# A change to a kernel

A Trainium2 kernel in raw Bass. Each change is traced through the code before it is run; then its result is given, and at the end why.

## The inputs

From the reference program:

~~~python
kernel_name = 'mk_early_fusion_d1_tok_img768_r4_2a2ab4'
~~~

The reference program's inputs, by name, type and shape:

~~~text
x: float32 [32, 3, 96, 96]
txt: float32 [32, 128, 192]
L0_tok_ln1_g: float32 [768]
L0_tok_ln1_b: float32 [768]
L0_tok_W_lin: float32 [768, 192]
L0_tok_b_lin: float32 [192]
L0_tok_ln2_g: float32 [192]
L0_tok_ln2_b: float32 [192]
L0_tok_pos_embedding: float32 [1, 37, 192]
L0_tok_cls_token: float32 [1, 1, 192]
L0_attn_Wq: float32 [192, 192]
L0_attn_bq: float32 [192]
L0_attn_Wk: float32 [192, 192]
L0_attn_bk: float32 [192]
L0_attn_Wv: float32 [192, 192]
L0_attn_bv: float32 [192]
L0_ffn_ln1_g: float32 [192]
L0_ffn_ln1_b: float32 [192]
L0_ffn_in_w: float32 [576, 192]
L0_ffn_in_b: float32 [576]
L0_ffn_out_w: float32 [192, 192]
L0_ffn_out_b: float32 [192]
L0_ffn_mlp_w1: float32 [192, 768]
L0_ffn_mlp_b1: float32 [768]
L0_ffn_mlp_w2: float32 [768, 192]
L0_ffn_mlp_b2: float32 [192]
L0_ffn_ln2_g: float32 [192]
L0_ffn_ln2_b: float32 [192]
L0_ffn_gate_w: float32 [4, 192]
L0_ffn_gate_b: float32 [4]
L0_ffn_exp_w1: float32 [4, 192, 768]
L0_ffn_exp_b1: float32 [4, 768]
L0_ffn_exp_w2: float32 [4, 768, 192]
L0_ffn_exp_b2: float32 [4, 192]
~~~

## The kernel

This version passes the check below. Parts that the changes do not touch are left out, as marked.

~~~python
from contextlib import ExitStack
import numpy as np
import concourse.bass as bass
from concourse import mybir
F32 = mybir.dt.float32
F32R = mybir.dt.float32r
ALU = mybir.AluOpType
ACT = mybir.ActivationFunctionType
AX_X = mybir.AxisListType.X
I32 = mybir.dt.int32
P = 128
B = 32
# ... lines 13 to 15 left out
S = NIMG + NTXT
# ... lines 17 to 20 left out
HID = 768
NH = 12
HD = D // NH
NE = 4
NF = NE + 1
PAIRS = B // 2
KP = PD // P
KH = HID // P
# ... lines 29 to 31 left out
TB = 120
TG = 4
GT = TB * TG
GROUPS = B * S // GT
# ... lines 36 to 75 left out
def build_program(nc, a, out):
    ctx = ExitStack()
    def sem(name):
        return ctx.enter_context(nc.semaphore(name))
# ... lines 80 to 85 left out
    PS = ctx.enter_context(nc.psum_tensor("PS", [P, 8, 512], F32))
# ... lines 87 to 90 left out
    b1c = sb(ctx, "b1c", [P, NF, KH])
    g2c = sb(ctx, "g2c", [P, 2])
    b2c = sb(ctx, "b2c", [P, 2])
    gwf = sb(ctx, "gwf", [P, 2, NE])
# ... lines 95 to 146 left out
        at = 0
# ... lines 148 to 162 left out
    rw2 = sb(one, "rw2", [P, NF, KH, D])
# ... lines 164 to 175 left out
    w2r = sb(two, "w2r", [P, NF, KH, 2 * D], F32R)
    b2r = sb(two, "b2r", [P, NF, D], F32R)
    ones = sb(two, "ones", [P, TB], F32R)
    tri = sb(two, "tri", [P, NE, NE])
    earlier = sb(two, "earlier", [TB, TB], F32R)
# ... lines 181 to 188 left out
    sel = sb(two, "sel", [TB, TG * NE], F32R)
# ... lines 190 to 224 left out
    ZF = sb(two, "ZF", [P, 2, GT])
    earlier_f = ZF[0:TB, 0, 0:TB]
# ... lines 227 to 230 left out
    GH0 = sb(two, "GH0", [P, KH, GT], F32R)
    GL0 = sb(two, "GL0", [P, KH, GT], F32R)
# ... lines 233 to 235 left out
    GH1 = sb(two, "GH1", [P, KH, GT], F32R)
    GL1 = sb(two, "GL1", [P, KH, GT], F32R)
    GH, GL = (GH0, GH1), (GL0, GL1)
# ... lines 239 to 248 left out
    dve_step = sem("dve_step")
# ... lines 250 to 309 left out
    zf_ready = sem("zf_ready")
    gate_ps = sem("gate_ps")
    ldiff_ready = sem("ldiff_ready")
    lexp_ready = sem("lexp_ready")
    sel_ready = sem("sel_ready")
    prefix_ps = sem("prefix_ps")
    prefix_read_done = sem("prefix_read_done")
# ... lines 317 to 323 left out
    down_read = sem("down_read")
# ... lines 325 to 345 left out
    HALF = (range(KH // 2), range(KH // 2, KH))
    GATE_AT = 2 * D
    PREFIX_AT = GATE_AT + TG * NE
    def prefix_bank(n):
        return 4 if n < GROUPS - 2 else 7
    def xbuf(i):
        return (i + 1) % 2
# ... lines 353 to 358 left out
    def _(sp):
# ... lines 360 to 395 left out
        def load_raw(f):
            s = raw_in[f]
            w1 = a["mlp_w1"] if f == 0 else a["exp_w1"][f - 1]
            w2 = a["mlp_w2"] if f == 0 else a["exp_w2"][f - 1]
            sp.dma_start(rw1[:, f, 0, :], w1[0:P, :]).then_inc(s, 16)
            for r in range(2):
                sp.dma_start(rw1[64 * r:64 * r + 64, f, 1, :], w1[P:D, :]).then_inc(s, 16)
            sp.dma_start(rw2[:, f, :, :], w2.rearrange("(k p) d -> p k d", p=P)).then_inc(s, 16)
# ... lines 404 to 411 left out
        vec(gwf[:, 0, :], a["gate_wT"][0:P, :])
        for r in range(2):
            vec(gwf[64 * r:64 * r + 64, 1, :], a["gate_wT"][P:D, :])
# ... lines 415 to 473 left out
        for i in range(2, TILES):
# ... lines 475 to 479 left out
            sp.wait_ge(up_ps, (GROUPS + i - 1) * KH)
# ... lines 481 to 485 left out
    def _(pool):
# ... lines 487 to 554 left out
        nc.gpsimd.memset(ZF[64:P, 1, :], 0.0).then_inc(pool_step, 1)
# ... lines 556 to 567 left out
        def lexp(n):
            pool.wait_ge(ldiff_ready, n + 1)
# ... lines 570 to 620 left out
    def _(act):
# ... lines 622 to 632 left out
        def exps(i, u):
# ... lines 634 to 636 left out
            for c in range(3):
                for r in range(2):
                    to = r * (NTXT + 64)
                    last = nc.scalar.activation(PX[:, u % 2, c, to:to + S], PS[:, 2 * (u % 2) + r, c * S:(c + 1) * S], ACT.Exp,
                                                bias=nb[:, u, 3 * r + c:3 * r + c + 1], scale=-1.0)
# ... lines 642 to 670 left out
        def queries(j):
            for m, vs in ((0, (0, 2)), (0, (1, 3)), (2, (4,)), (2, (5,))):
# ... lines 673 to 675 left out
                for v in vs:
                    to = Q[:, v, :].rearrange("p (b q) -> p b q", b=2)[:, :, 0:S]
                    last = nc.scalar.activation(to, PS[:, qk_bank(m), 0:2 * SE].rearrange("p (b q) -> p b q", b=2)[:, :, 0:S], ACT.Identity,
                                                bias=qb[:, v:v + 1], scale=own[:, v % 4:v % 4 + 1])
# ... lines 680 to 750 left out
        nc.scalar.activation(ones[:, :], ident[:, 0:TB], ACT.Copy, scale=0.0, bias=1.0).then_inc(phase_done, 1)
# ... lines 752 to 754 left out
        def scaled(k, to):
            return nc.scalar.activation(to, PS[0:KD[k], k, 0:GT], ACT.Identity, bias=b2c[0:KD[k], k:k + 1], scale=g2c[0:KD[k], k:k + 1])
        def gate_input(n):
            act.wait_ge(zfT_ps, n + 1)
            for k in range(2):
                last = scaled(k, ZF[0:KD[k], k, :])
            last.then_inc(zf_ready, 1)
        def row_high(i):
            at = xbuf(i)
            act.wait_ge(actT_ps, GROUPS + i + 1)
            act.wait_ge(actT_ready, GROUPS + i)
            for k, high in ((0, XH[:, at, :]), (1, XS[0:64, at, :])):
                scaled(k, ZF[0:KD[k], k, :])
                last = scaled(k, high)
            last.then_inc(actT_hi, 1)
        def gelu(base, m, bias):
            act.wait_ge(up_ps, base + m + 1)
            act.wait_ge(hid_ready, base + m + 1)
            nc.scalar.activation(GF[:, m % 3, :], PS[:, 2 + m % 2, 0:GT], ACT.Gelu, bias=bias, scale=1.0).then_inc(gelu_ready, 1)
        def mlp_gelus(n, ms):
            for m in ms:
                gelu(n * KH, m, b1c[:, 0, m:m + 1])
                act.wait_ge(gelu_ready, n * KH + m + 1 + 2)
                copy(GH[0][:, m, :], GF[:, m % 3, :]).then_inc(high_ready, 1)
        def step(n, at):
            mlp_gelus(n, range(KH))
# ... lines 781 to 792 left out
        def turn(i):
            base = (GROUPS + i + 1) * KH
# ... lines 795 to 797 left out
            for m in range(KH):
                gelu(base, m, b1c[:, bass.ds(e + 1, 1), m:m + 1].rearrange("p a b -> p (a b)"))
                if m == KH // 2 - 1 and i < 0:
                    row_high(i + 2)
                if m == KH // 2 - 1 and i == 0:
# ... lines 803 to 808 left out
    def _(dve):
        steps = Steps(dve_step, dve)
        tt, ts, cp = nc.vector.tensor_tensor, nc.vector.tensor_scalar, nc.vector.tensor_copy
        stt = nc.vector.scalar_tensor_tensor
        dve.wait_ge(pool_step, 5)
        steps.link(ts(head_at[:, :], head_at[:, :], 63, None, ALU.bitwise_and))
        steps.link(ts(own[:, :], head_at[:, :], HD, None, ALU.is_lt))
# ... lines 816 to 824 left out
        for k in range(KP):
            ts(wlin[:, k, :], wlin[:, k, :], lnp_g[:, k:k + 1], None, ALU.mult)
        for k in range(2):
            for to, w in ((wqkr, wqk[:, k, :, :]), (wvr, wv[:, k, :])):
                steps.link(ts(to[:, 2 * k], w, fg[:, k:k + 1], None, ALU.mult))
# ... lines 830 to 833 left out
        ts(qb[:, 0:4], own[:, :], qkb[:, 0:1], None, ALU.mult)
        ts(qb[:, 4:6], own[:, 0:2], qkb[:, 2:3], None, ALU.mult)
# ... lines 836 to 841 left out
        def stats(j, k, src, n, wide=False):
# ... lines 843 to 848 left out
            ts(ve[:, k - 1, 0:n], mv[:, k - 1, 0:n, 1], EPS, None, ALU.add).then_inc(var_ready[k - 1], 1)
        def normed(j, k, src, dst, n):
            dve.wait_ge(rstd_ready[k - 1], j + 1)
            for t in range(n):
                last = ts(dst(t), src(t), mv[:, k - 1, t, 0:1], rs[:, k - 1, t:t + 1], ALU.subtract, ALU.mult)
# ... lines 854 to 909 left out
        def keys(j, m):
            dve.wait_ge(qk_ps, j * 3 + (0, 3, 2)[m])
            def part(src, to, at, key, n):
                cols = PS[src, qk_bank(m), 0:2 * SE].rearrange("p (b q) -> p b q", b=2)[:, :, key:key + n]
                return ts(K[to, m - 1, :, at:at + n], cols, qkb[src, m:m + 1], -HEAD_SCALE, ALU.add, ALU.mult)
# ... lines 915 to 1014 left out
        before = steps.base + steps.k
# ... lines 1016 to 1030 left out
        nc.vector.memset(mx[:, 0, 2:3], 0.0).then_inc(down_read, 4)
# ... lines 1032 to 1034 left out
        steps.link(nc.vector.memset(b2r[:, :, :].bitcast(F32), 0.0))
        dve.wait_ge(vec_in, NVEC * 16)
        steps.link(cp(b2r[0:1, :, :], rb2[:, :, :]))
        tt(b2r[32:33, :, :], rb2[:, :, :], b2r[0:1, :, :].bitcast(F32), ALU.subtract)
        w2_low(0)
        dve.wait_ge(pool_step, 11)
        cp(earlier[:, :], earlier_f[:, :])
        cp(tile_i[:, :], plan[:, 0, :])
        cp(tile_rows[:, :], plan[:, 1, :])
        def row_low(i):
            at = xbuf(i)
            dve.wait_ge(actT_hi, GROUPS + i + 1)
            tt(XL[:, at, :], ZF[:, 0, :], XH[:, at, :].bitcast(F32), ALU.subtract)
            tt(XS[64:P, at, :], ZF[0:64, 1, :], XS[0:64, at, :].bitcast(F32), ALU.subtract).then_inc(actT_ready, 1)
        def mlp_hidden(n, ms):
            for m in ms:
                dve.wait_ge(high_ready, n * KH + m + 1)
                tt(GL[0][:, m, :], GF[:, m % 3, :], GH[0][:, m, :].bitcast(F32), ALU.subtract).then_inc(hid_ready, 1)
        def row_hidden(i, at, ms):
            base = (GROUPS + i) * KH
            for m in ms:
                dve.wait_ge(gelu_ready, base + m + 1 + 2)
                steps.link(cp(GH[at][:, m, :], GF[:, m % 3, :]))
                tt(GL[at][:, m, :], GF[:, m % 3, :], GH[at][:, m, :].bitcast(F32), ALU.subtract).then_inc(hid_ready, 1)
        def mlp_sum(n):
# ... lines 1060 to 1067 left out
            cp(flag[:, 0:1], X[:, n % XBUF, 0, 0:1]).then_inc(down_read, 4)
        def mlp_stats(n, ts):
            for t in ts:
                last = nc.vector.bn_stats(st2[:, t, :], X[:, n % XBUF, t, :])
            steps.link(last)
        def mlp_moments():
# ... lines 1074 to 1077 left out
            ts(ve2[:, :], mv2[:, :, 1], EPS, None, ALU.add).then_inc(var2_ready, 1)
        def x2_normed(n):
# ... lines 1080 to 1083 left out
            for t in range(TG):
                last = ts(to[:, t, 0:D], X[:, n % XBUF, t, :], mv2[:, t, 0:1], rs2[:, t:t + 1], ALU.subtract, ALU.mult)
            last.then_inc(z2_ready, 1)
            cp(to[:, :, D + NE].bitcast(I32), token_id[:, n, :])
        def routing(n):
            dve.wait_ge(gate_ps, n + 1)
            steps.link(tt(lg[:, :, :], PS[0:TB, 7, GATE_AT:GATE_AT + TG * NE].rearrange("p (t e) -> p t e", t=TG),
                          gbb[0:TB, :].unsqueeze(1).to_broadcast([TB, TG, NE]), ALU.add))
            steps.link(nc.vector.tensor_reduce(top[:, :], lg[:, :, :], AX_X, ALU.max))
            tt(ldf[:, :, :], lg[:, :, :], top[:, :].unsqueeze(2).to_broadcast([TB, TG, NE]), ALU.subtract).then_inc(ldiff_ready, 1)
# ... lines 1094 to 1101 left out
            ts(sel[:, :], rank[:, :, :].rearrange("p t e -> p (t e)"), float(TOPK), None, ALU.is_lt).then_inc(sel_ready, 1)
# ... lines 1103 to 1110 left out
        def prefix_read(n):
            dve.wait_ge(prefix_ps, n + 1)
            o = PS[0:TB, prefix_bank(n), PREFIX_AT:PREFIX_AT + TG * NE + NE]
            steps.link(tt(pos[:, :, :], o[:, 0:TG * NE].rearrange("p (t e) -> p t e", t=TG),
                          carry[:, :].unsqueeze(1).to_broadcast([TB, TG, NE]), ALU.add))
            tt(carry[:, :], carry[:, :], o[:, TG * NE:TG * NE + NE], ALU.add).then_inc(prefix_read_done, 1)
# ... lines 1117 to 1136 left out
        def assign(lo, n):
# ... lines 1138 to 1147 left out
            ts(plan[:, 1, lo:lo + n], tile_start[:, 0:n], float(LIST_ROWS - GT), None, ALU.min).then_inc(plan_ready, 1)
        def plan_early():
# ... lines 1150 to 1152 left out
            steps.link(ts(ntile[:, :], ahead[:, :], -1.0, None, ALU.mult))
            steps.link(ts(taken[:, :], ntile[:, :], float(EARLY), 0.0, ALU.add, ALU.max))
# ... lines 1155 to 1163 left out
        def step(n):
            later = n > 0
            if later:
# ... lines 1167 to 1169 left out
            if later:
                mlp_stats(n - 1, (2, 3))
            mlp_hidden(n, (1,))
            if later:
                mlp_moments()
            mlp_hidden(n, (2, 3))
            if later:
# ... lines 1177 to 1196 left out
        def row_out(i, ts_of):
# ... lines 1198 to 1201 left out
            for t in ts_of:
                dve.wait_ge(down_ps, (GROUPS + i) * TG + t + 1)
                w = cs[:, i, t:t + 1]
                steps.link(ts(YO[:, at, t, :], PS[0:TB, 4 + t, 0:D], w, None, ALU.mult))
                stt(YO[:, at, t, :], PS[0:TB, 4 + t, D:2 * D], w, YO[:, at, t, :], ALU.mult, ALU.add).then_inc(down_read, 1)
                dve.wait_ge(down_read, (GROUPS + i + 1) * TG + t + 1)
# ... lines 1208 to 1225 left out
        def turn(i):
            n = GROUPS - 2 + i
            if i + 1 < TILES:
                row_hidden(i + 1, (i + 1) % 2, range(KH))
# ... lines 1230 to 1245 left out
    def _(pe):
        def mm(o, l, r, start=True, stop=True):
            return nc.tensor.matmul(o, l, r, start=start, stop=stop)
# ... lines 1249 to 1252 left out
        for m in range(2):
            for k in range(2):
                last = mm(PS[0:KA[m], 0, m * DA:(m + 1) * DA], wqa[0:KD[k], k, P * m:P * m + KA[m]], wka[0:KD[k], k, :], k == 0, k == 1)
        last.then_inc(setup_ps, 1)
        pe.wait_ge(setup_dve, 1)
        for k in range(KP):
            last = mm(PS[:, 2, 0:D], lnp_rep[:, k, :], wlin[:, k, :], k == 0, k == KP - 1)
        last.then_inc(setup_ps, 1)
        for m in range(3):
            for k in range(2):
                mm(PS[:, 3, m:m + 1], wqk[0:KD[k], k, m, :], fb[0:KD[k], k:k + 1], k == 0, k == 1)
        for k in range(2):
            last = mm(PS[:, 4, 0:D], fb_rep[0:KD[k], k, :], wv[0:KD[k], k, :], k == 0, k == 1)
# ... lines 1266 to 1270 left out
        for k in range(2):
            last = mm(PS[:, 6, 0:D], vbT[:, k, :], ow[:, k, :], k == 0, k == 1)
# ... lines 1273 to 1282 left out
        def scores(i, u, first=False):
# ... lines 1284 to 1293 left out
            for c in range(3):
                for half in range(2):
# ... lines 1296 to 1298 left out
                    if t < 2:
                        last = mm(PS[:, bank, col:col + S], q[:, D * t:D * t + P], k[:, t, :])
                    else:
                        for b in range(2):
                            last = mm(PS[64 * b:64 * b + 64, bank, col:col + S], q[:, D * b + P:D * b + D], k[:, b, :])
# ... lines 1304 to 1324 left out
        def patch_tokens(j, core):
# ... lines 1326 to 1328 left out
            for k in range(KP):
                last = mm(PS[:, 6, 0:D], XNT[:, k, :], wlin[:, k, :], k == 0, k == KP - 1)
# ... lines 1331 to 1336 left out
        def lin_y(j):
            pe.wait_ge(xaT_ready, j + 1)
            for m in range(2):
                for k in range(2):
                    last = mm(PS[0:KA[m], 6 + m, 0:2 * S].rearrange("p (b q) -> p b q", b=2), AT[0:KA[k], k, P * m:P * m + KA[m]],
                              XAT[0:KA[k], k, :, 0:S], k == 0, k == 1)
                last.then_inc(lin_y_ps, 1)
        def lin_v(j):
            pe.wait_ge(lin_y_ready, j * 2 + 1)
            for b in range(2):
                for k in range(2):
                    mm(PS[:, 6, b * D:(b + 1) * D], XAT[0:KA[k], k, b, 0:P], wva[0:KA[k], k, :], k == 0, k == 1)
            pe.wait_ge(lin_y_ready, j * 2 + 2)
            for k in range(2):
                for b in range(2):
                    last = mm(PS[64 * b:64 * b + 64, 7, 0:D], XAT[0:KA[k], k, b, P:D], wva[0:KA[k], k, :], k == 0, k == 1)
            last.then_inc(lin_v_ps, 1)
        def lin_m(j):
            pe.wait_ge(lin_v_ready, j + 1)
            for b in range(2):
                for k in range(2):
                    last = mm(PS[:, 6, b * S:(b + 1) * S], XAT[0:KA[k], k, b, 0:P], YB[0:KA[k], k, b, :], k == 0, k == 1)
            last.then_inc(lin_m_ps, 1)
            for k in range(2):
                for b in range(2):
                    last = mm(PS[64 * b:64 * b + 64, 7, 0:S], XAT[0:KA[k], k, b, P:D], YB[0:KA[k], k, b, :], k == 0, k == 1)
            last.then_inc(lin_m_ps, 1)
        def lin_tokens(j, b):
# ... lines 1365 to 1367 left out
            mm(o, MT[:, b, q], VL[:, b, :], True, False)
            mm(o, MI[64 * b:64 * b + NIMG, q], VL[64 * b:64 * b + NIMG, 2, :], False, True)
            if b == 1:
                q = slice(P, D)
                image_out = [PS[64 * c:64 * c + 64, 6 + c, D:2 * D] for c in range(2)]
                for c in range(2):
                    mm(image_out[c], MT[:, c, q], VL[:, c, :], True, False)
                for c in range(2):
                    own = slice(64 * c, 64 * c + NIMG)
                    last = mm(image_out[c], MI[own, q], VL[own, 2, :], False, True)
# ... lines 1378 to 1383 left out
        def split_product(o, ws, cols, weights_stay, first_of=None):
            zh, zl, zs = (cols(t) for t in (ZH, ZL, ZS))
            parts = ((ws[:, 0], zh), (ws[:, 1], zh), (ws[:, 0], zl), (ws[:, 2], zs), (ws[:, 3], zs))
            for n, (w, z) in enumerate(parts):
                if n == 2 and first_of is not None:
                    pe.wait_ge(zT_ready, first_of + 1)
                last = mm(o, *((w, z) if weights_stay else (z, w)), n == 0, n == 4)
            return last
        def queries_keys(j, ms):
            for m in ms:
# ... lines 1394 to 1406 left out
        def contexts_T(i, b):
# ... lines 1408 to 1411 left out
            for c in range(3):
# ... lines 1413 to 1417 left out
                for k in range(2):
                    for j in range(4):
                        half, r = j // 2, j % 2
                        last = mm(PS[32 * j:32 * j + 32, bank, col:col + S], VX[:, k, b, 4 * c + j, :],
# ... lines 1422 to 1435 left out
            last.then_inc(cnT_ps, 1)
        def project(i):
            pe.wait_ge(cnT_ready, i + 1)
            for t in range(3):
                o = PS[:, 3, t * D:(t + 1) * D] if t < 2 else PS[:, 4, 0:D]
                for k in range(2):
                    last = mm(o, CNT[:, k, P * t:P * t + P], ow[:, k, :], k == 0, k == 1)
            last.then_inc(proj_ps, 1)
        def body(i, lin=True, patch=True, core=True, first=False):
            if core:
                scores(i, 0)
            if lin:
                patch_tokens(i + 1, core)
            if core:
                scores(i, 1, first)
                transpose_probs(i, 0, 1)
                values(i, lin)
                scores(i, 2)
                transpose_probs(i, 2, 3)
                scores(i, 3)
            if lin:
                tokens_T(i + 1, core)
            if core:
                transpose_probs(i, 4, 5)
            if lin:
                lin_y(i + 1)
            if core:
                transpose_probs(i, 6)
                scores(i, 4)
                transpose_probs(i, 7)
            if lin:
                lin_v(i + 1)
            if core:
                transpose_probs(i, 8)
                scores(i, 5)
                transpose_probs(i, 9)
            if lin:
                lin_m(i + 1)
            if core:
                transpose_probs(i, 10, 11)
            if lin:
                lin_tokens(i + 1, 0)
            if core:
                transpose_probs(i, 12)
            if lin:
                lin_tokens(i + 1, 1)
            if core:
                transpose_probs(i, 13, 14)
                contexts_T(i, 0)
                transpose_probs(i, 15, 16, 17)
                contexts_T(i, 1)
            if patch:
                patches_T(i + 2)
            if core:
                contexts(i, 0)
                contexts(i, 1)
            if lin:
                z_T(i + 1, patch)
            if core:
                contexts(i, 2)
                normed_T(i)
            if lin:
                queries_keys(i + 1, (0, 2, 1))
            if core:
                project(i)
        patches_T(0, True)
        body(-1, core=False)
        body(0, first=True)
        with pe.Fori(1, PAIRS - 2) as i:
            body(i)
        body(PAIRS - 2, patch=False)
        body(PAIRS - 1, lin=False, patch=False)
        def transpose_group(x, ps):
            for t in range(TG):
                for k in range(2):
                    last = tr(PS[0:KD[k], k, TB * t:TB * t + TB], x[:, t, P * k:P * k + KD[k]], TB)
            last.then_inc(ps, 1)
        def tokens_in(n):
            pe.wait_ge(x_in[n % XBUF], 16 * (n // XBUF) + 16)
            transpose_group(X[:, n % XBUF, :, :], actT_ps)
# ... lines 1516 to 1522 stand in the diff
                pe.wait_ge(gelu_ready, s * KH + m + 1)
                mm(o, w(0, m), xh, True, False)
                mm(o, w(0, m), xl, False, False)
# ... lines 1526 to 1532 stand in the diff
                for k in range(KH):
                    if t == 0:
# ... lines 1535 to 1564 stand in the diff
            pe.wait_ge(z2_ready, n + 1)
            pe.wait_ge(actT_ready, n + 3)
            transpose_group(R[n % RBUF], zfT_ps)
# ... lines 1568 to 1574 stand in the diff
            if n + 1 < GROUPS:
                tokens_in(n + 1)
            else:
                rows_T(0)
            if n > 2:
                pe.wait_ge(prefix_read_done, n - 2)
            down(n, GH[0], GL[0], mlp_w2, b2r[:, 0, :], (0, 1))
# ... lines 1582 to 1592 stand in the diff
        for n in range(GROUPS):
            step(n, n % 2)
        def turn(i):
            at, last = i % 2, GROUPS - 1
            if i + 1 < TILES:
                w1 = lambda part, m: w1r[:, 2 - at, part, P * m:P * m + P]
                pe.wait_ge(w1_in[1 - at], 16 * ((i + 1) // 2) + 16)
                pe.wait_ge(actT_ready, GROUPS + i + 2)
                up(GROUPS + i + 1, xbuf(i + 1), w1, HALF[0])
                if i < 0:
# ... lines 1603 to 1609 stand in the diff
                if i == 0:
                    pe.wait_ge(plan_ready, 1)
                    pe.wait_ge(w2lo_ready, NF)
                e = pe.value_load(plan[0:1, 0, i:i + 1], min_val=0, max_val=NE - 1)
                w2 = lambda k, n: w2r[:, bass.ds(e + 1, 1), k, 0:n].rearrange("p o c -> p (o c)")
                b2 = b2r[:, bass.ds(e + 1, 1), :].rearrange("p o c -> p (o c)")
                if 0 < i < TILES - 2:
                    rows_T(i + 2)
                if i == 0:
# ... lines 1619 to 1633 stand in the diff
_RENAMED = {
    "txt": "txt", "lnp_g": "L0_tok_ln1_g", "lnp_b": "L0_tok_ln1_b", "W_lin": "L0_tok_W_lin", "b_lin": "L0_tok_b_lin",
    "ln2_g": "L0_tok_ln2_g", "ln2_b": "L0_tok_ln2_b", "pos": "L0_tok_pos_embedding", "cls": "L0_tok_cls_token",
    "Wq": "L0_attn_Wq", "bq": "L0_attn_bq", "Wk": "L0_attn_Wk", "bk": "L0_attn_bk", "bv": "L0_attn_bv",
    "f1_g": "L0_ffn_ln1_g", "f1_b": "L0_ffn_ln1_b", "in_b": "L0_ffn_in_b", "out_b": "L0_ffn_out_b",
    "mlp_w1": "L0_ffn_mlp_w1", "mlp_b1": "L0_ffn_mlp_b1", "mlp_w2": "L0_ffn_mlp_w2", "mlp_b2": "L0_ffn_mlp_b2",
    "f2_g": "L0_ffn_ln2_g", "f2_b": "L0_ffn_ln2_b", "gate_b": "L0_ffn_gate_b",
    "exp_w1": "L0_ffn_exp_w1", "exp_b1": "L0_ffn_exp_b1", "exp_w2": "L0_ffn_exp_w2", "exp_b2": "L0_ffn_exp_b2",
}
_TRANSPOSED = {"WvT": "L0_attn_Wv", "in_wT": "L0_ffn_in_w", "out_wT": "L0_ffn_out_w", "gate_wT": "L0_ffn_gate_w"}
def attention_constants(np_, v):
    f = np_.zeros
    c = {name: f((128,) + shape, np_.float32) for name, shape in SETUP_COLS + CONST_COLS}
    c["wlin"][:] = v["W_lin"].reshape(KP, 128, D).transpose(1, 0, 2)
    c["lnp_g"][:], c["lnp_b"][:] = v["lnp_g"], v["lnp_b"]
    for name, source in (("lin_bias", v["b_lin"]), ("vb", v["in_b"][2 * D:3 * D][V_COLS]), ("ob", v["out_b"])):
        c[name][:] = source
    for b in range(2):
        c["g2m"][64 * b + 1:64 * b + NIMG] = v["ln2_g"]
        c["b2m"][64 * b:64 * b + NIMG] = v["pos"][0, 0:NIMG]
        c["clsb"][64 * b + 1:64 * b + NIMG] = v["ln2_b"]
        c["clsb"][64 * b] = v["cls"].reshape(-1)
    for k in range(2):
        rows, n = slice(128 * k, 128 * k + KD[k]), KD[k]
        for name, w, bias in (("wqa", "Wq", "bq"), ("wka", "Wk", "bk")):
            c[name][0:n, k, 0:D], c[name][0:n, k, D] = v[w][rows], v[bias][rows]
        c["wva"][0:n, k] = v["WvT"][rows]
        for at in range(0, 128, n):
            to = slice(at, at + n)
            c["wv"][to, k] = v["in_wT"][rows, 2 * D:3 * D][:, V_COLS]
            c["fg"][to, k], c["fb"][to, k] = v["f1_g"][rows], v["f1_b"][rows]
            c["wqk"][to, k] = v["in_wT"][rows][:, QK_COLS].reshape(n, 3, 128)
    c["wva"][64, 1] = v["bv"]
    c["qkb"][:] = v["in_b"][QK_COLS].reshape(3, 128).T
    return [np_.ascontiguousarray(np_.concatenate([c[name].reshape(128, -1) for name, _ in cols], axis=1))
            for cols in (SETUP_COLS, CONST_COLS)]
def kernel(**inputs):
    import numpy as _np
    import concourse.bacc as _bacc
    from concourse import mybir as _mybir
    from concourse.bass_utils import run_bass_kernel_spmd as _run
    nc = _bacc.Bacc("TRN2", target_bir_lowering=False, num_devices=1)
    laid = {name: _np.ascontiguousarray(inputs[source]) for name, source in _RENAMED.items()}
    laid |= {name: _np.ascontiguousarray(_np.asarray(inputs[source]).T) for name, source in _TRANSPOSED.items()}
    laid["out_wT"] = _np.ascontiguousarray(laid["out_wT"][V_COLS])
    for name in ("lnp_g", "lnp_b", "mlp_b1"):
        laid[name] = _np.ascontiguousarray(laid[name].reshape(-1, 128).T)
    laid["exp_b1"] = _np.ascontiguousarray(laid["exp_b1"].reshape(4, -1, 128).transpose(2, 0, 1))
    x = _np.asarray(inputs["x"]).reshape(32, 3, 6, 16, 6, 16)
    laid["patches"] = _np.ascontiguousarray(x.transpose(0, 2, 4, 3, 5, 1)).reshape(32, 36, 768)
    laid["setup_const"], laid["attn_const"] = attention_constants(_np, laid)
    for name in ("lnp_g", "lnp_b", "W_lin", "b_lin", "ln2_g", "ln2_b", "pos", "cls", "Wq", "bq", "Wk", "bk", "bv", "f1_g", "f1_b",
                 "in_b", "out_b", "WvT", "in_wT"):
        del laid[name]
    arrays, args = {}, {}
    for name, v in laid.items():
        arrays[f"in_{name}"] = v
        args[name] = nc.dram_tensor(f"in_{name}", v.shape, _mybir.dt.from_np(v.dtype), kind="ExternalInput").ap()
    out = nc.dram_tensor("out", (ROWS + GT, D), _mybir.dt.from_np(_np.dtype("float32")), kind="ExternalOutput").ap()
    build_program(nc, args, out)
    r = _run(nc, [arrays], core_ids=[0])
    return r.results[0]["out"][0:ROWS].reshape(B, S, D)
~~~

## The check

Each version is built for the chip and then run in the instruction-level simulator with its race detector on. The run must end, and the outputs must be finite and agree with the reference within bounds. A version can fail by a data race, a semaphore race, a deadlock, NaN or inf, wrong values, a read of memory that it has not written, or a refusal by the build. The simulator fills memory that was never written with NaN and refuses most reads of bytes that still belong to an earlier tile.

## Change 1, to the kernel above

~~~diff
--- before.py
+++ after.py
@@ -1516,7 +1516,7 @@
         def rows_T(i):
             pe.wait_ge(rows_in[i % 2], 16 * (i // 2) + 16)
             transpose_group(RT[:, i % 2, :, :], actT_ps)
-        def up(s, at, w, ms):
+        def up(s, at, w, ms, gate_of=None):
             xh, xl, xs = XH[:, at, :], XL[:, at, :], XS[:, at, :]
             for m in ms:
                 o = PS[:, 2 + m % 2, 0:GT]
@@ -1526,7 +1526,9 @@
                 mm(o, w(1, m), xh, False, False)
                 mm(o, w(2, m), xs, False, False)
                 mm(o, w(3, m), xs, False, True).then_inc(up_ps, 1)
-        def down(s, gh, gl, w, bias, ts):
+                if gate_of is not None and m >= KH - TG:
+                    gate(gate_of, s - 1, m - KH + TG)
+        def down(s, gh, gl, w, bias, ts, prefix_of=None):
             for t in ts:
                 bank = PS[0:TB, 4 + t, :]
                 pe.wait_ge(down_read, s * TG + t + 1)
@@ -1535,30 +1537,35 @@
                         pe.wait_ge(hid_ready, s * KH + k + 1 + 3)
                     mm(bank[:, 0:2 * D], gh[:, k, TB * t:TB * t + TB], w(k, 2 * D), k == 0, False)
                     mm(bank[:, 0:D], gl[:, k, TB * t:TB * t + TB], w(k, D), False, False)
+                    if prefix_of is not None and k < TG:
+                        prefix(prefix_of, s, k)
                 mm(bank[:, 0:D], ones[:, :], bias, False, True).then_inc(down_ps, 1)
-        def gate(n, s):
-            pe.wait_ge(zf_ready, n + 1)
-            pe.wait_ge(down_read, s * TG + 3 + 1)
-            if n > 0:
-                pe.wait_ge(ldiff_ready, n)
-            for t in range(TG):
-                o = PS[0:TB, 7, GATE_AT + NE * t:GATE_AT + NE * t + NE]
-                for k in range(2):
-                    last = mm(o, ZF[:, k, TB * t:TB * t + TB], gwf[:, k, :], k == 0, k == 1)
-            last.then_inc(gate_ps, 1)
-        def prefix(n, s):
-            pe.wait_ge(sel_ready, n + 1)
-            pe.wait_ge(down_read, s * TG + 3 + 1)
-            if n > 0:
-                pe.wait_ge(prefix_read_done, n)
+        def gate(n, s, t):
+            if t == 0:
+                pe.wait_ge(zf_ready, n + 1)
+                pe.wait_ge(down_read, s * TG + 3 + 1)
+                if n > 0:
+                    pe.wait_ge(ldiff_ready, n)
+            o = PS[0:TB, 7, GATE_AT + NE * t:GATE_AT + NE * t + NE]
+            for k in range(2):
+                last = mm(o, ZF[:, k, TB * t:TB * t + TB], gwf[:, k, :], k == 0, k == 1)
+            if t == TG - 1:
+                last.then_inc(gate_ps, 1)
+        def prefix(n, s, d):
             o, w = PS[0:TB, prefix_bank(n), PREFIX_AT:PREFIX_AT + TG * NE], TG * NE
-            mm(o, earlier[:, :], sel[:, :], True, False)
-            for d in range(1, TG):
+            if d == 0:
+                pe.wait_ge(sel_ready, n + 1)
+                pe.wait_ge(down_read, s * TG + 3 + 1)
+                if n > 0:
+                    pe.wait_ge(prefix_read_done, n)
+                mm(o, earlier[:, :], sel[:, :], True, False)
+            else:
                 mm(o[:, NE * d:w], ones[0:TB, :], sel[:, 0:w - NE * d], False, d == TG - 1)
-            o = PS[0:TB, prefix_bank(n), PREFIX_AT + w:PREFIX_AT + w + NE]
-            for t in range(TG):
-                last = mm(o, ones[0:TB, :], sel[:, NE * t:NE * t + NE], t == 0, t == TG - 1)
-            last.then_inc(prefix_ps, 1)
+            if d == TG - 1:
+                o = PS[0:TB, prefix_bank(n), PREFIX_AT + w:PREFIX_AT + w + NE]
+                for t in range(TG):
+                    last = mm(o, ones[0:TB, :], sel[:, NE * t:NE * t + NE], t == 0, t == TG - 1)
+                last.then_inc(prefix_ps, 1)
         mlp_w1 = lambda part, m: w1r[:, 0, part, P * m:P * m + P]
         mlp_w2 = lambda k, n: w2r[:, 0, k, 0:n]
         def gated_T(n):
@@ -1568,7 +1575,7 @@
         def step(n, at):
             later = n > 0
             pe.wait_ge(actT_ready, n + 1)
-            up(n, at, mlp_w1, range(KH))
+            up(n, at, mlp_w1, range(KH), n - 2 if n > 1 else None)
             if n == 0:
                 pe.wait_ge(w2lo_ready, 1)
                 pe.wait_ge(pool_step, 11)
@@ -1582,11 +1589,9 @@
             if later:
                 gated_T(n - 1)
             down(n, GH[0], GL[0], mlp_w2, b2r[:, 0, :], (2,))
-            if later:
-                gate(n - 1, n)
             if n > 1:
-                prefix(n - 2, n)
-            down(n, GH[0], GL[0], mlp_w2, b2r[:, 0, :], (3,))
+                pe.wait_ge(ldiff_ready, n - 1)
+            down(n, GH[0], GL[0], mlp_w2, b2r[:, 0, :], (3,), n - 2 if n > 1 else None)
         tokens_in(0)
         pe.wait_ge(phase_done, 3)
         pe.wait_ge(w1lo_ready, 1)
@@ -1603,7 +1608,7 @@
                     rows_T(1)
                 if i == 0:
                     gated_T(last)
-                up(GROUPS + i + 1, xbuf(i + 1), w1, HALF[1])
+                up(GROUPS + i + 1, xbuf(i + 1), w1, HALF[1], last - 1 if i < 0 else None)
             if i >= 0:
                 if i == EARLY:
                     pe.wait_ge(plan_ready, 2)
@@ -1619,15 +1624,15 @@
                     pe.wait_ge(prefix_read_done, GROUPS - 2)
                 down(GROUPS + i, GH[at], GL[at], w2, b2, (0, 1, 2))
                 if i == 0:
-                    gate(last, GROUPS)
+                    pe.wait_ge(ldiff_ready, GROUPS - 1)
+                    for t in range(TG):
+                        gate(last, GROUPS, t)
                     rows_T(2)
-                if i < 2:
-                    prefix(last - 1 + i, GROUPS + i)
                 if i == 1:
                     pe.wait_ge(ldiff_ready, GROUPS)
                 if i == 2:
                     pe.wait_ge(prefix_read_done, GROUPS)
-                down(GROUPS + i, GH[at], GL[at], w2, b2, (3,))
+                down(GROUPS + i, GH[at], GL[at], w2, b2, (3,), last - 1 + i if i < 2 else None)
         for i in range(-1, TILES):
             turn(i)
     ctx.close()
~~~

### Trace

1. The hunks in order.
   - `up` gains `gate_of`. After each `m >= KH - TG` it runs `gate(gate_of, s - 1, m - KH + TG)`, which touches bank 7 from column GATE_AT, ZF, zf_ready, down_read, ldiff_ready and gate_ps.
   - `down` gains `prefix_of` and calls `prefix(prefix_of, s, k)` for k < TG, touching bank 4 or 7 at PREFIX_AT, `sel` and prefix_ps.
   - `gate` and `prefix` are cut into four pieces each. Their waits sit only in piece 0 and their increment only in piece 3.
   - `step` passes `n - 2` to `up`, drops gate(n-1) and the whole prefix, and adds a wait `ldiff_ready >= n - 1` before the last `down`.
   - `turn` passes `last - 1` to the HALF[1] `up` when i < 0. For i = 0 it waits `ldiff_ready >= GROUPS - 1` and runs four gate pieces. Its prefixes move into `down`.

2. Piece indices in `step`. KH = 768/128 = 6 and TG = 4, so KH - TG = 2. With `ms = range(KH)`, m = 2, 3, 4, 5 give t = 0, 1, 2, 3. All four pieces run, so the waits and the gate_ps increment are present.

3. Prefix pieces in `down`. k = 0..3 give d = 0..3. Piece 0 writes all 16 columns, pieces 1 to 3 accumulate, and piece 3 also forms the totals and increments prefix_ps.
   - In a step, prefix goes to bank 4 while the surrounding product goes to bank 7, so a start flag in bank 4 does not touch the open bank 7 group.
   - For n >= GROUPS - 2, `prefix_bank` returns 7. That happens in turn(0) and turn(1), inside `down(..., (3,))`, whose `bank` is also 7. There `mm(bank[:, 0:2 * D], ..., k == 0, False)` opens a group and piece 0 then issues start=True in the same bank. The totals loop issues start=True again at `t == 0`, inside k = 3.
   - The Trainium skill's PSUM page says a first matmul clears written bits over the whole 2 KiB bank in the quadrants written. Here both products cover TB = 120 partitions, so all four quadrants are cleared.
   - At k = 0 the group's product is in columns 0 to 2D. Piece 0 clears those bits, so the k = 1 product overwrites the k = 0 product instead of adding. The totals at k = 3 clear again, so k = 4 overwrites the earlier sum. The expert tile's t = 3 rows lose terms in turns 0 and 1. On the chip this is a value fault, found on paper.

4. Is gate(n-2) in `up(n)` ordered with the vector engine's read of bank 7? At n = 2, `gate(0, 1, 0)` waits `down_read >= 1*4 + 3 + 1 = 8`. down_read starts with 4, from the memset of `mx`, and each sum adds 4, so 8 means that the sum for group 0 is finished. `down(1, ..., (3,))` has already waited for 8, so nothing new is learned.
   - The sum for group 1 follows that `down` and is what brings down_read to 12. The removed order, `gate(n-1, n)`, waited for `4n + 4`, so it did cover the previous sum.
   - The other waits are zf_ready >= 1 and, with n = 0, no ldiff wait. In `up(2)`, m = 2 waits `gelu_ready >= 15`. With two counts at the start that means gelu (2, 0), and that gelu's `hid_ready >= base + 1`, with three at the start, means hidden (1, 3).
   - None of these follows the sum for group 1. The body of `mlp_sum` is left out, but its `down_read` increment of 4 closes it, and bank 7 holds its t = 3 product. A tensor write and a vector read of bank 7 therefore appear unordered here, in disjoint columns. The PSUM page says such a pair collides whatever the columns are.

5. Routing read of bank 7 against `down(3)`. Formerly the prefix wait on sel_ready stood before `down(3)`. Now the added `ldiff_ready >= n - 1` covers routing(n-2), whose read of PS precedes its ldiff increment. That place closes.

6. ZF in the steps. gate(n-2) reads ZF in `up(n)`, before `tokens_in(n + 1)` and `gated_T(n - 1)` in tensor order. `gate_input` waits for zfT_ps of the later transpose, which completes after those matmuls. Overwriting ZF is therefore ordered in the steps as far as printed.

7. Turn(-1) by hand, with GROUPS = 11 if S = 165; the number does not matter. The tensor engine runs `up(..., HALF[0])` with m = 0, 1, 2 and no gate, then `rows_T(1)`, then `up(..., HALF[1], last - 1)` with m = 3, 4, 5.
   - The calls are `gate(last - 1, ..., t)` with t = 1, 2, 3. Piece t = 0 belongs to m = 2, which is in HALF[0], so it is never issued.
   - Columns GATE_AT to GATE_AT + 4 are not rewritten for group last - 1, while piece 3 still increments gate_ps. Routing would take an older group's logits for that quarter. The zf_ready, down_read and ldiff waits are skipped too, since they are under `if t == 0`.

8. ZF in turn(-1). The scalar engine's turn(-1) runs `row_high(i + 2)`, that is row_high(1), after gelu m = 2. It waits `actT_ps >= GROUPS + 2`, which `rows_T(1)` satisfies, and `actT_ready >= GROUPS + 1`, from row_low(0). It then writes `ZF[0:KD[k], k, :]` through `scaled`.
   - The tensor engine, after `rows_T(1)`, reads `ZF[:, k, ...]` in gate pieces 1 to 3, in m = 3, 4, 5. Does any wait put the write after those reads? The actT_ps increment comes before the reads on the tensor queue, and neither of row_high's waits is raised by the gate.
   - Does a wait put the reads before the write? `up` m = 3 needs gelu m = 1 and m = 4 needs gelu m = 2; both may come before row_high(1). For m = 5, gelu m = 3 follows row_high(1) on the scalar queue, so piece 3 would read row data. Pieces 1 and 2 have no order with the write.
   - In the old version gate(last - 1) stood in step GROUPS - 1, before `rows_T(1)`, so the transpose's count covered the read. That cover is gone.

9. Turn(0). The whole gate(last) passes GROUPS and waits `4*GROUPS + 4`, as before, and stands before `rows_T(2)`. That one closes.

10. Weighing. The faults of steps 3 and 7 lie late. Before them come unordered accesses: bank 7 in the steps, from group 2, and ZF in turn(-1), where the printed lines show no edge between a scalar write and tensor reads of the same bytes. No wait cycle was found. The run is expected to stop first on a data race.

Verdict before the run: it fails with a data race (chance of passing: 3 in 100).

### Result

The version failed with a data race.

~~~text
PsumBankConflict: PSUM bank conflict (core 0): PE WRITE(PS) and the earlier DVE READ(PS) both use PSUM bank 7, partitions 0-31, and nothing orders them: the earlier instruction is DVE instruction #1467 and engine PE is only synchronized with DVE instructions through #1464.
Prior Instruction I-5470 : DVE TensorTensor wait:S[dve_step]>=271 out=[dt.float32@X_set+768:[[3072, 120], [1, 768]]] in=[dt.float32@PS_set+2240:[[4096, 120], [512, 4], [1, 192]], dt.float32@X_set+768:[[3072, 120], [1, 768]]] op=AluOpType.add  update:S[dve_step]++1
Current Instruction I-9437 :  PE Matmult wait:S[down_read]>=8 out=[dt.float32@PS_set+3968:[[4096, 120], [1, 4]]] in=[dt.float32@gwf_set:[[8, 128], [1, 4]], dt.float32@ZF_set:[[960, 128], [1, 120]]] start_tensor_calc=True stop_tensor_calc=False tile_size=(128, 128) tile_position=(0, 0) 
~~~

## Trying a fix

Step 4 found it: gate(0) in `up(2)` carries `down_read>=8`, while DVE #1467 reads bank 7 for group 1, whose sum brings 12; PE knows only #1464. Pass `s`. Steps 3, 7 and 8 name three further faults, mended by placing those calls outside.

~~~diff
--- before.py
+++ after.py
@@ -1528,5 +1528,5 @@
                 mm(o, w(3, m), xs, False, True).then_inc(up_ps, 1)
                 if gate_of is not None and m >= KH - TG:
-                    gate(gate_of, s - 1, m - KH + TG)
+                    gate(gate_of, s, m - KH + TG)
         def down(s, gh, gl, w, bias, ts, prefix_of=None):
             for t in ts:
@@ -1592,4 +1592,7 @@
             if n > 1:
                 pe.wait_ge(ldiff_ready, n - 1)
+            if n == GROUPS - 1:
+                for t in range(TG):
+                    gate(n - 1, n, t)
             down(n, GH[0], GL[0], mlp_w2, b2r[:, 0, :], (3,), n - 2 if n > 1 else None)
         tokens_in(0)
@@ -1609,5 +1612,5 @@
                 if i == 0:
                     gated_T(last)
-                up(GROUPS + i + 1, xbuf(i + 1), w1, HALF[1], last - 1 if i < 0 else None)
+                up(GROUPS + i + 1, xbuf(i + 1), w1, HALF[1])
             if i >= 0:
                 if i == EARLY:
@@ -1633,5 +1636,8 @@
                 if i == 2:
                     pe.wait_ge(prefix_read_done, GROUPS)
-                down(GROUPS + i, GH[at], GL[at], w2, b2, (3,), last - 1 + i if i < 2 else None)
+                if i < 2:
+                    for d in range(TG):
+                        prefix(last - 1 + i, GROUPS + i, d)
+                down(GROUPS + i, GH[at], GL[at], w2, b2, (3,))
         for i in range(-1, TILES):
             turn(i)
~~~

The gate in `up(n)` now waits for `4n + 4`, the previous sum. Gate(last - 1) again precedes `rows_T(1)` with all four pieces, and the bank 7 prefixes precede the open product. The steps keep their interleaving. The new risk is a wait cycle: the left-out vector lines could put routing(n - 2) before hidden (n, 0), which `up` m = 5 needs. The sum itself precedes hidden (n, 1), so success is more likely than not. Chance of passing: 77 in 100.

The patched version passed the check.

The run confirms that the patched build ends without a reported race and with values in bounds; it was not run on a chip. Passing `s` cures the order found in step 4. The other three hunks were tested only together with it, so none is proven alone. They give up spreading gate(last - 1) through `up` and the two bank 7 prefixes through `down`; every step from n = 2 on keeps both for group n - 2. The forecast's place for the sum rests on the printed `mlp_stats(n - 1, (2, 3))`, and its wait cycle on left-out lines. That risk was not new with the patch: change 1 already put the last gate piece, which raises gate_ps, after `m` = 5 of `up`.

## Why change 1 failed

The deciding rule, from the Trainium skill's PSUM page, is that two engines must not use one bank and quadrant at once, whatever the columns. Before the change, `gate(n - 1, n)` waited for 4n + 4, which includes the preceding sum. The page measures wrong data and an error on trn2, so on a chip the vector read could return wrong data and the run end with an error if the two overlap (not run).

The trace in hindsight. The forecast before the first run was right, and step 4 decided it: its wait of 1*4 + 4 = 8 falls short of group 1's sum, and 15 for `gelu_ready` and hidden (1, 3) recount correctly. The starts of two and three are inferred from the printed `+ 2` and `+ 3`, and the body of `mlp_sum` is left out.

The faults of steps 3, 7 and 8 never showed in a run of their own. The patched version has none of them: its bank 7 prefixes stand before the `down` of t = 3, the `up` of turn -1 takes no gate, and all four pieces of gate(last - 1) run in step GROUPS - 1, before `rows_T(1)`.

To carry over. When a matmul into a shared PSUM bank is moved to another place on its queue, find the last access by another engine to that bank and quadrant before the new place, whatever its columns, and recompute the count that a semaphore wait must reach to cover it.
